# Rescheduling the output-projection slots in the shared extra-PSUM timetable of the pipelined group-norm attention kernel

A Trainium2 kernel in raw Bass, reviewed for correctness before it was run.

## The reference

~~~python
import numpy as np
import jax
import jax.numpy as jnp
def _softmax(x, axis=-1):
    return jax.nn.softmax(x, axis=axis)
def _gelu(x):
    return jax.nn.gelu(x, approximate=True)
def _silu(x):
    return jax.nn.silu(x)
def _sigmoid(x):
    return jax.nn.sigmoid(x)
def _layernorm(x, axis=-1, eps=1e-05):
    m = jnp.mean(x, axis=axis, keepdims=True)
    v = jnp.var(x, axis=axis, keepdims=True)
    return (x - m) / jnp.sqrt(v + eps)
def _scatter_add(tgt, idx, src, axis=0):
    return tgt.at[idx].add(src)
def _segment_sum(src, seg, n):
    return jax.ops.segment_sum(src, seg, n)
kernel_name = 'mk_conv_preact_d1_conv_nchw384_r2_6287c4'
def setup_inputs(seed: int=0):
    np.random.seed(seed)
    _w = jnp.asarray
    def _rec_inputs():
        import jax
        import jax.numpy as jnp
        _gk = jax.random.key(seed)
        x = -0.0001538 + 1 * jax.random.normal(jax.random.fold_in(_gk, 1), (16, 192, 32, 32), jnp.float32)
        return x
    x = _rec_inputs()
    def _L0_conv_setup():
        import jax, jax.numpy as jnp
        import numpy as np
        DIM = 192
        DIM_HEAD = 32
        NUM_HEAD = DIM // DIM_HEAD
        SCALE = DIM_HEAD ** (-0.5)
        key = jax.random.key(seed)
        k1, k2, k3, k4 = jax.random.split(key, 4)
        x = jax.random.normal(k1, (16, DIM, 32, 32), dtype=jnp.float32)
        qkv_w = jax.random.normal(k2, (3 * DIM, DIM), dtype=jnp.float32) * DIM ** (-0.5)
        proj_w = jax.random.normal(k3, (DIM, DIM), dtype=jnp.float32) * DIM ** (-0.5)
        proj_b = jax.random.normal(k4, (DIM,), dtype=jnp.float32) * 0.01
        return {'x': x, 'qkv_w': qkv_w, 'proj_w': proj_w, 'proj_b': proj_b}
    _L0_conv_all = _L0_conv_setup()
    _L0_conv_in = {k: v for k, v in _L0_conv_all.items() if k in ('qkv_w', 'proj_w', 'proj_b')}
    del _L0_conv_all
    return {'x': x, 'L0_conv_qkv_w': _L0_conv_in['qkv_w'], 'L0_conv_proj_w': _L0_conv_in['proj_w'], 'L0_conv_proj_b': _L0_conv_in['proj_b']}
def reference(x, L0_conv_qkv_w, L0_conv_proj_w, L0_conv_proj_b):
    import jax
    import jax.numpy as jnp
    def _L0_conv_ref(x, qkv_w, proj_w, proj_b):
        import jax, jax.numpy as jnp
        import numpy as np
        DIM = 192
        DIM_HEAD = 32
        NUM_HEAD = DIM // DIM_HEAD
        SCALE = DIM_HEAD ** (-0.5)
        B, C, H, W = x.shape
        N = H * W
        xt = x.reshape(B, C, N).transpose(0, 2, 1)
        qkv = jnp.einsum('bnc,oc->bno', xt, qkv_w)
        qkv = qkv.reshape(B, N, 3, NUM_HEAD, DIM_HEAD).transpose(2, 0, 3, 1, 4)
        q, k, v = (qkv[0], qkv[1], qkv[2])
        attn = jnp.einsum('bhnd,bhmd->bhnm', q, k) * SCALE
        attn = jax.nn.softmax(attn, axis=-1)
        out = jnp.einsum('bhnm,bhmd->bhnd', attn, v)
        out = out.transpose(0, 2, 1, 3).reshape(B, N, C)
        out = jnp.einsum('bnc,oc->bno', out, proj_w) + proj_b
        return out.transpose(0, 2, 1).reshape(B, C, H, W)
    def _gn(v, G=32, eps=1e-05):
        B_, C_, H_, W_ = v.shape
        g = v.reshape(B_, G, C_ // G, H_, W_)
        m = jnp.mean(g, axis=(2, 3, 4), keepdims=True)
        s = jnp.var(g, axis=(2, 3, 4), keepdims=True)
        return ((g - m) / jnp.sqrt(s + eps)).reshape(v.shape)
    def _ln_c(v, eps=1e-06):
        m = jnp.mean(v, axis=1, keepdims=True)
        s = jnp.var(v, axis=1, keepdims=True)
        return (v - m) / jnp.sqrt(s + eps)
    def _ln_t(v, eps=1e-05):
        m = jnp.mean(v, axis=-1, keepdims=True)
        s = jnp.var(v, axis=-1, keepdims=True)
        return (v - m) / jnp.sqrt(s + eps)
    def _to_tokens(v):
        B_, C_, H_, W_ = v.shape
        return v.reshape(B_, C_, H_ * W_).transpose(0, 2, 1)
    def _from_tokens(t, like):
        B_, C_, H_, W_ = like.shape
        return t.transpose(0, 2, 1).reshape(B_, C_, H_, W_)
    x = x + _L0_conv_ref(_gn(x), L0_conv_qkv_w, L0_conv_proj_w, L0_conv_proj_b)
    return x
_drawn_inputs = setup_inputs
def setup_inputs(seed=0):
    import zlib
    import numpy as np
    out = dict(_drawn_inputs(seed))
    spreads = {}
    factors = {'L0_conv_proj_b': 6.007}
    for name, (base, spread) in spreads.items():
        noise = np.random.default_rng([zlib.crc32(name.encode()), seed]).standard_normal(out[name].shape)
        drawn = base * np.exp(spread * noise) if base else spread * noise
        out[name] = jnp.asarray(drawn.astype(out[name].dtype))
    for name, factor in factors.items():
        out[name] = (out[name] * factor).astype(out[name].dtype)
    return out
~~~

## The kernel before

This version passed the check below.

Parts that the change does not touch are left out, as marked.

~~~python
from contextlib import ExitStack
from math import sqrt
import numpy as np
import concourse.bass as bass
from concourse import mybir
F32 = mybir.dt.float32
F16 = mybir.dt.float16
ALU = mybir.AluOpType
ACT = mybir.ActivationFunctionType
AX_X = mybir.AxisListType.X
BATCH = 16
C = 192
H = W = 32
N = H * W
HEADS = 6
D = C // HEADS
GROUPS = 32
GROUP = C // GROUPS
EPS = 1e-5
SCALE = D ** -0.5
P = 128
HALF = 512
HALVES = N // HALF
TILES = N // P
PAIRS = HEADS // 2
SLOTS = PAIRS * TILES
CB = C - P
SCORE_UNITS = 4
SCORE_BANKS = 2
MAX_BANKS = 3
MAX_UNITS = SCORE_UNITS * SLOTS // MAX_BANKS
RING = 4
PAIR_RING = 4
OM = C // 2
STACK = 3 * D
SHIFTED = STACK + 2
SHIFT = 2.0 ** 15
LIMIT = 8192.0
XHAT_MAX = sqrt(GROUP * N)
PROJ_LIMIT = 64.0
LEAD = 12
SHIFT_SLOTS = {5: 1, 13: 2, 21: 0}
STATS_AT = ((16, 1), (16, 3), (17, 1), (17, 3))
AGGREGATE_AT = (20, 2)
MEAN_SLOT, VAR_SLOT = 0, 2
XHAT_AT = ((3, 3), (4, 1), (5, 3), (6, 1), (6, 3), (7, 3), (9, 1), (9, 3))
XLO_SLOTS = (8, 10)
QK_FIRST_SLOTS = (12, 13, 14, 15, 16, 17)
QK_SECOND_SLOTS = (17, 19, 22)
V_SECOND_SLOTS = (14, 15, 18, 20)
V_SLOTS = (7, 8, 11, 22)
QK_SLOTS = (12, 16, 19)
QK_LATE_SLOTS = (3, 4, 6)
PROJ_SLOTS = (14, 15, 18, 20)
STACK_SLOTS = {7: 0, 9: 1, 11: 2}
LOAD_SLOT = 10
HEADS_TAKEN = TILES
SUMS_TAKEN = TILES + 5
SUMS_SPREAD = TILES + 6
INVERTED = TILES + 7
INV_SPREAD = TILES + 8
DIVIDED = TILES + 9
MOVED = (23, 20, 20)
QUAD = 4
QUAD_ADDED = QUAD + 2
QUAD_COUNTED = QUAD + 5
COUNT_UNIT, HEADS_UNIT, SUMS_UNIT = 3, 2, 3
STATS = 9
XHAT = 8
LO = 2
MOVE = 16
ATTN_MOVES = 4
STACK_MOVES = 6
class Step:
    def __init__(self, b, at, extras):
        self.b = b
        self.parity = at % 2
        self.attend = 0 <= at < BATCH
        self.follow = 0 <= at + 1 < BATCH
        self.project_in = 0 <= at + 2 < BATCH
        self.take_stats = 0 <= at + 3 < BATCH
        self.tail = 0 <= at - 1 < BATCH
        self.qk_slots = {-2: QK_FIRST_SLOTS, -1: QK_SECOND_SLOTS}.get(at, QK_SLOTS)
        self.v_slots = V_SECOND_SLOTS if at == -1 else V_SLOTS
        self.late = at >= 0 and self.follow
        self.extras = extras
    def extra(self, s):
        if s in SHIFT_SLOTS and (self.follow if SHIFT_SLOTS[s] == 0 else self.attend):
            return "shift", SHIFT_SLOTS[s]
        if self.project_in and s in (MEAN_SLOT, VAR_SLOT):
            return ("mean", 0) if s == MEAN_SLOT else ("var", 0)
        if self.follow and s in self.v_slots:
            return "v", self.v_slots.index(s)
        if self.project_in and s in self.qk_slots:
            return "qk", self.qk_slots.index(s)
        if self.late and s in QK_LATE_SLOTS:
            return "qk", len(QK_SLOTS) + QK_LATE_SLOTS.index(s)
        if self.tail and s in PROJ_SLOTS:
            return "proj", PROJ_SLOTS.index(s)
        return None
    def maxed(self, s):
        if s < SLOTS - LEAD:
            return (self.b, self.parity, s + LEAD) if self.attend else None
        return (self.b + 1, 1 - self.parity, s + LEAD - SLOTS) if self.follow else None
    def shifted(self, pair):
        return (self.b + 1, 1 - self.parity) if pair == 0 else (self.b, self.parity)
    def made(self, i):
        return (self.b + 2, self.parity) if i < len(self.qk_slots) else (self.b + 1, 1 - self.parity)
    def ordinal(self, slot):
        return self.extras + sum(self.extra(s) is not None for s in range(slot))
    def due(self, s, offset, every):
        at = s - offset
        if at % every == 0 and at >= 0 and self.attend:
            return [(self.b, self.parity, at // every)]
        if at % every == 0 and -SLOTS <= at < 0 and self.tail:
            return [(self.b - 1, 1 - self.parity, (at + SLOTS) // every)]
        return []
    def moved(self, s):
        return [x for p in range(PAIRS) for x in self.due(s, MOVED[p], TILES) if x[2] == p]
SPREAD = 4 * HALF // P
SETUP = 19
LOOP_FIRST, LOOP_END = 1, 13
def run_steps(eng, step):
    extras = 0
    for at in range(-3, LOOP_FIRST):
        st = Step(at, at, extras)
        step(st)
        extras = st.ordinal(SLOTS)
    per = Step(LOOP_FIRST, LOOP_FIRST, 0).ordinal(SLOTS)
    with eng.Fori(0, (LOOP_END - LOOP_FIRST) // 2) as i:
        for k in range(2):
            step(Step(2 * i + (LOOP_FIRST + k), LOOP_FIRST + k, 2 * per * i + (extras + per * k)))
    extras += per * (LOOP_END - LOOP_FIRST)
    for at in range(LOOP_END, BATCH + 1):
        st = Step(at, at, extras)
        step(st)
        extras = st.ordinal(SLOTS)
def due(count):
    return not isinstance(count, int) or count > 0
def group_norm_attention(nc, x, qkv_wT, proj_wT, proj_b, group_mean, identity, out):
    with ExitStack() as ctx:
        def sb(name, shape, dt):
            return ctx.enter_context(nc.sbuf_tensor(name, shape, dt))
        def psum(name, shape):
            return ctx.enter_context(nc.psum_tensor(name, shape, F32))
        def sem(name):
            return ctx.enter_context(nc.semaphore(name))
        scores_ps = psum("scores_ps", [P, SCORE_BANKS, HALF])
        max_ps = psum("max_ps", [P, MAX_BANKS, HALF])
        extra_ps = psum("extra_ps", [P, HALF])
        heads_ps = psum("heads_ps", [P, HALF])
        sums_ps = psum("sums_ps", [P, HALF])
        q_stack = sb("q_stack", [P, 2, HEADS, N], F16)
        k_stack = sb("k_stack", [P, 2, HEADS, N], F16)
        v_sb = sb("v_sb", [P, 2, TILES, C], F32)
        probs = sb("probs", [P, 2, RING, N], F32)
        prob_pairs = sb("prob_pairs", [P, 2, PAIR_RING, N], F32)
        xhat_a_hi = sb("xhat_a_hi", [P, 2, N], F16)
        xhat_a_lo = sb("xhat_a_lo", [P, 2, N], F16)
        xhat_b = sb("xhat_b", [P, 2, N], F16)
        xhat = sb("xhat", [P, 2, N], F32)
        x_sb = sb("x_sb", [P, 2, N], F32)
        qk_hi = sb("qk_hi", [P, 3, N], F16)
        qk_lo = sb("qk_lo", [P, 3, N], F16)
        heads_sb = sb("heads_sb", [P, 2, HALF], F32)
        sums_sb = sb("sums_sb", [P, HALF], F32)
        sums_spread = sb("sums_spread", [P, SPREAD], F32)
        inv_spread = sb("inv_spread", [P, SPREAD], F32)
        inv_rows = nc.dram_tensor("inv_rows", (4, HALF), F32, kind="Internal").ap()
        inv_sb = sb("inv_sb", [P, HALF], F32)
        heads_out = sb("heads_out", [P, HALF], F32)
        heads_hi = sb("heads_hi", [P, HALF], F16)
        heads_lo = sb("heads_lo", [P, HALF], F16)
        attn_a_hi = sb("attn_a_hi", [P, N], F16)
        attn_a_lo = sb("attn_a_lo", [P, N], F16)
        attn_b = sb("attn_b", [P, N], F16)
        x_res = sb("x_res", [OM, 2, N], F32)
        projected = sb("projected", [OM, 2, HALF], F32)
        w_f32 = prob_pairs[:, 0, 0:2, 0:3 * C]
        wp_f32 = prob_pairs[:, 0, 2:4, 0:C]
        w_abs = prob_pairs[:, 1, 0:2, 0:3 * C]
        wp_abs = prob_pairs[:, 1, 2:4, 0:C]
        w_hi = sb("w_hi", [P, 2, 3 * C], F16)
        w_lo = sb("w_lo", [P, 2, 3 * C], F16)
        wp_hi = sb("wp_hi", [P, 2, C], F16)
        wp_lo = sb("wp_lo", [P, 2, C], F16)
        bias = sb("bias", [OM, 2], F32)
        mean_a = sb("mean_a", [P, 2, P], F32)
        mean_b = sb("mean_b", [CB, 2, P], F32)
        ident = sb("ident", [P, P], F32)
        ones = sb("ones", [P, P], F32)
        l1_max = sb("l1_max", [P, 4], F32)
        unscale = sb("unscale", [P, 4], F32)
        rescale = sb("rescale", [P, 4], F32)
        proj_unscale = sb("proj_unscale", [P, 1], F32)
        exp_scale = sb("exp_scale", [P, 1], F32)
        half_stats = sb("half_stats", [P, 2, HALVES, 6], F32)
        chan_stats = sb("chan_stats", [P, 2, 2], F32)
        neg_mu = sb("neg_mu", [P, 2], F32)
        mu_off = sb("mu_off", [P, 2], F32)
        mu_off2 = sb("mu_off2", [P, 2], F32)
        chan_var = sb("chan_var", [P, 2], F32)
        var_eps = sb("var_eps", [P, 2], F32)
        minus_half = sb("minus_half", [P, 2], F32)
        rstd = sb("rstd", [P, 2], F32)
        neg_mu_rstd = sb("neg_mu_rstd", [P, 2], F32)
        half_max = sb("half_max", [P, 2, TILES, HALVES], F32)
        neg_max = sb("neg_max", [P, 2 * TILES], F32)
        shift_rows = sb("shift_rows", [2 * TILES, 2, P], F16)
        const_loaded = sem("const_loaded")
        setup = sem("setup")
        l1_ready = sem("l1_ready")
        shift_set = sem("shift_set")
        x_loaded = sem("x_loaded")
        stats_step = sem("stats_step")
        halves_seen = sem("halves_seen")
        rstd_step = sem("rstd_step")
        xhat_ready = sem("xhat_ready")
        xlo_ready = sem("xlo_ready")
        max_filled = [sem(f"max_filled{i}") for i in range(MAX_BANKS)]
        max_read = [sem(f"max_read{i}") for i in range(MAX_BANKS)]
        extra_filled = sem("extra_filled")
        extra_freed = sem("extra_freed")
        qk_hi_ready = sem("qk_hi_ready")
        stacked = [sem(f"stacked{p}") for p in range(PAIRS)]
        neg_max_ready = sem("neg_max_ready")
        shift_step = sem("shift_step")
        shift_moved = sem("shift_moved")
        scores_ready = sem("scores_ready")
        probs_ready = sem("probs_ready")
        pairs_added = sem("pairs_added")
        heads_done = sem("heads_done")
        sums_done = sem("sums_done")
        quads_added = sem("quads_added")
        heads_taken = sem("heads_taken")
        sums_taken = sem("sums_taken")
        sums_spread_out = sem("sums_spread_out")
        inverted = sem("inverted")
        inv_gathered = sem("inv_gathered")
        inv_broadcast = sem("inv_broadcast")
        divided = sem("divided")
        heads_hi_ready = sem("heads_hi_ready")
        heads_lo_ready = sem("heads_lo_ready")
        proj_taken = sem("proj_taken")
        residual_added = sem("residual_added")
        attn_moved = sem("attn_moved")
        res_loaded = sem("res_loaded")
        y_stored = sem("y_stored")
        block = ctx.enter_context(nc.Block())
        @block.sync
        def _(sp):
            sp.dma_start(w_f32[:, 0, :], qkv_wT[0:P, :]).then_inc(const_loaded, MOVE)
            for r in range(2):
                sp.dma_start(w_f32[CB * r:CB * (r + 1), 1, :], qkv_wT[P:C, :]).then_inc(const_loaded, MOVE)
# ... lines 255 to 549 left out
        def _(pool):
            nc.gpsimd.memset(k_stack[STACK:SHIFTED, :, :, :], SHIFT).then_inc(shift_set, 1)
            def step(st):
                for s in range(SLOTS):
# ... lines 554 to 580 left out
                    for j, par, p in st.due(s, DIVIDED + 2, TILES):
                        k = PAIRS * j + p
                        pool.wait_ge(heads_hi_ready, k + 1)
                        nc.gpsimd.tensor_tensor(heads_lo[:, :], heads_out[:, :], heads_hi[:, :],
                                                ALU.subtract).then_inc(heads_lo_ready, 1)
                    if st.tail and s - 1 in PROJ_SLOTS:
                        i = PROJ_SLOTS.index(s - 1)
                        t, half = divmod(i, 2)
                        pool.wait_ge(extra_freed, st.ordinal(s - 1) + 1)
# ... lines 590 to 746 left out
def kernel(x, L0_conv_qkv_w, L0_conv_proj_w, L0_conv_proj_b):
# ... lines 748 to 761 left out
    ins = [nc.dram_tensor(name, a.shape, mybir.dt.from_np(a.dtype), kind="ExternalInput").ap()
           for name, a in arrays.items()]
    out = nc.dram_tensor("out", (BATCH, C, N), F32, kind="ExternalOutput").ap()
# ... lines 765 to 768 left out
~~~

## The change

Each step of the pipeline has 24 slots, and small matmul jobs (statistics, q/k and v projections, shift transposes, output projection) take turns in one PSUM bank, `extra_ps`, at fixed slots. The change moves the last of the four output-projection jobs of the previous batch one slot later, from 20 to 21. That gives the jobs around it more room, while still finishing before pair 0 of the current batch is moved into the attention buffers at slot 23. Ordinals for `extra_filled` and `extra_freed` are derived from the timetable, so they follow the new slot automatically.

~~~diff
--- before.py
+++ after.py
@@ -50,9 +50,9 @@
 V_SECOND_SLOTS = (14, 15, 18, 20)
 V_SLOTS = (7, 8, 11, 22)
 QK_SLOTS = (12, 16, 19)
 QK_LATE_SLOTS = (3, 4, 6)
-PROJ_SLOTS = (14, 15, 18, 20)
+PROJ_SLOTS = (14, 15, 18, 21)
 STACK_SLOTS = {7: 0, 9: 1, 11: 2}
 LOAD_SLOT = 10
 HEADS_TAKEN = TILES
 SUMS_TAKEN = TILES + 5
~~~

## The check

The check is the build for the chip, then a run in the instruction-level simulator with its race detector on. The run must end, and the outputs must be finite and agree with the reference within bounds. The ways it can end:

A. it passes
B. a data race: two accesses to the same memory (SBUF, PSUM or DRAM) that nothing orders, a PSUM bank conflict among them
C. a semaphore race: a wait that different increments can meet, or an increment or clear that is not ordered with a wait and can change what the wait sees
D. deadlock or hang: instructions wait on each other for ever, whether the build finds the cycle, the simulator stops, or the run times out
E. NaN or inf turns up in an output or on the way
F. wrong values: finite, but they differ from the reference by more than the check allows
G. a read of memory that was never written or still holds another tile's data, or an access out of bounds
H. the build refuses the kernel: no space, an operand or instruction that the hardware rules do not allow, or a check of the builder such as low-precision accumulation
I. the chip stops the program with an error

## The review, before the run

**Slot ownership (least trusted).** `extra(s)` returns one job per slot, and the first match wins. The first test is `if s in SHIFT_SLOTS and (self.follow if SHIFT_SLOTS[s] == 0 else self.attend)`, with `SHIFT_SLOTS = {5: 1, 13: 2, 21: 0}`. Slot 21 therefore belongs to `("shift", 0)` whenever `follow` holds. The test `if self.tail and s in PROJ_SLOTS` comes last.

`tail` holds for at = 1..16 and `follow` for at = -1..14. In steps 1..14 both hold, so slot 21 returns the shift and `("proj", 3)` is never returned. Only steps 15 and 16 still run it. Fourteen of the 64 projection jobs vanish: output block t = 1, half = 1 (channels 96..191, tokens 512..1023) of batches 0..13. The old slot 20 collided with nothing in a tail step: V_SLOTS are 7, 8, 11, 22, QK_SLOTS 12, 16, 19 and the late ones 3, 4, 6.

**Ordinals.** `ordinal` counts `self.extra(s) is not None`, so a full step falls from 19 extras to 18. `per` and `extras` are computed from the same function. Every loop trip (at 1..12) has the same set, so `extra_filled` and `extra_freed` stay consistent wherever engines dispatch through `extra()`. The bank protocol itself does not break.

**GpSimd consumer.** It does not ask `extra()`. It tests `if st.tail and s - 1 in PROJ_SLOTS`, so at s = 22 it still handles i = 3. Its wait, `pool.wait_ge(extra_freed, st.ordinal(s - 1) + 1)`, is met by the evacuation of the shift now at ordinal(21). It then adds a `projected` buffer that no job filled for i = 3.

`projected` is `[OM, 2, HALF]`. Whether its middle index is i % 2, half or t, that buffer was written earlier in the same step by i = 1 or i = 2. The read is therefore initialised and finite, but stale. The write it sees is ordered before it by the earlier `extra_freed` counts. The next write should be held by `residual_added`, which GpSimd still raises four times per batch, although that wait is in the omitted text.

**Size of the error.** The wrong block holds x plus another block's projection and bias. The bias is about 0.06 per channel, and the attention part is likely of the same order. The error is then around 0.1 on roughly 22 percent of the outputs. The hi/lo fp16 splitting suggests the bounds are much tighter than that.

**Possible hang.** `proj_taken` is declared, but its uses are not shown. If it is raised once per real projection and something waits for 4 per batch, it reaches only 3 after batch 0. The move of pair 0 at slot 23 is one candidate for such a wait. The waiter would then block, or be released late by the next batch's count. The visible consumer waits on `extra_freed` instead, which suggests that projection evacuations signal there. This is the main rival outcome.

**Attention buffers.** The move of pair 0 (`MOVED[0]` = 23) overwrites attn rows read by the previous batch's projections. A projection at 21 would still precede it, and a missing one removes a reader. No new overlap is seen.

**End of step.** GpSimd's s - 1 test reaches slot 22, inside the 24. A store keyed to three or more slots after the projection would fall off the end, but none is shown.

**Other items.** Shapes, dtypes, SBUF and PSUM allocation are untouched, so the build has no new reason to refuse. No path to NaN appears, since stale data is finite. Steps -3..0 have no tail and are unchanged.

A pass would need slot 21 to carry both jobs, and `extra` returns only one. The open question is whether a count stalls first or the run ends with a wrong quarter of each affected batch.

A 2%, B 4%, C 4%, D 31%, E 1%, F 55%, G 2%, H 1%, I 0%.

Forecast: F.

## The result

The version gave wrong values.

~~~text
output 0 (16, 192, 32, 32): relative error 6.818e-02 (under 2e-2 is asked for); farthest at (4, 100, 30, 4): -2.2374563217163086 for -1.5236009359359741
~~~

## The repair

A later version passed the same check. Against the failing version:

~~~diff
--- before.py
+++ after.py
@@ -45,19 +45,21 @@
 MEAN_SLOT, VAR_SLOT = 0, 2
 XHAT_AT = ((3, 3), (4, 1), (5, 3), (6, 1), (6, 3), (7, 3), (9, 1), (9, 3))
 XLO_SLOTS = (8, 10)
 QK_FIRST_SLOTS = (12, 13, 14, 15, 16, 17)
 QK_SECOND_SLOTS = (17, 19, 22)
 V_SECOND_SLOTS = (14, 15, 18, 20)
 V_SLOTS = (7, 8, 11, 22)
 QK_SLOTS = (12, 16, 19)
 QK_LATE_SLOTS = (3, 4, 6)
-PROJ_SLOTS = (14, 15, 18, 21)
+PROJ_SLOTS = (14, 15, 18, 20)
+EXTRA_SLOTS = (*SHIFT_SLOTS, MEAN_SLOT, VAR_SLOT, *V_SLOTS, *QK_SLOTS, *QK_LATE_SLOTS, *PROJ_SLOTS)
+assert len(set(EXTRA_SLOTS)) == len(EXTRA_SLOTS)
 STACK_SLOTS = {7: 0, 9: 1, 11: 2}
 LOAD_SLOT = 10
 HEADS_TAKEN = TILES
 SUMS_TAKEN = TILES + 5
 SUMS_SPREAD = TILES + 6
 INVERTED = TILES + 7
 INV_SPREAD = TILES + 8
 DIVIDED = TILES + 9
 MOVED = (23, 20, 20)
~~~

## Why

**The fault.** `extra(s)` assigns the shared bank `extra_ps` to one job per slot, and the first test that matches wins. The change puts slot 21 in `PROJ_SLOTS`, but 21 is already a key of `SHIFT_SLOTS = {5: 1, 13: 2, 21: 0}`. The shift test is the first line of `extra`, and `if self.tail and s in PROJ_SLOTS` is the last test.

For slot 21 the shift test needs `follow` (`0 <= at + 1 < BATCH`, so at = -1..14). A projection needs `tail` (`0 <= at - 1 < BATCH`, so at = 1..16). Both hold for at = 1..14, where slot 21 returns `("shift", 0)` and `("proj", 3)` is returned by no slot. The loop covers steps 1..12 and builds its flags from at = 1 or 2, where both are true. Steps 13 and 14 are unrolled and collide too. Steps 15 and 16 have no `follow`, so they still return the projection. Job 3 is lost for batches 0..13, which is 14 of 64 projection jobs.

**Why nothing else complained.** `ordinal` counts `self.extra(s) is not None`. A full step falls from 19 jobs to 18, and every count derived from it falls alike. GpSimd does not ask `extra`. It tests `if st.tail and s - 1 in PROJ_SLOTS`, so at s = 22 it still handles i = 3. In a full step 16 jobs precede slot 21, so `pool.wait_ge(extra_freed, st.ordinal(s - 1) + 1)` waits for 17 jobs beyond the step's base. Freeing the shift job meets that wait. Block 3 is then finished without a projection made for it.

**The message.** `divmod(3, 2)` gives t = 1, half = 1, which is channels 96..191 and tokens 512..1023. The farthest element, (4, 100, 30, 4), is batch 4, channel 100, token 30 * 32 + 4 = 964. It lies in that block, and batch 4 is among the affected ones. Its error is -2.2375 + 1.5236, about -0.71.

If the relative error is a ratio of norms, which the message does not say, then 6.818e-02 spread over 14/64 of the output means about 0.0682 / 0.468 = 0.15 of the output's rms inside the bad blocks. That is too small for a lost x, and fits x plus a wrong projection.

**The repair.** `PROJ_SLOTS = (14, 15, 18, 20)` is the cure. Slot 20 belongs to nothing else in a tail step, so all four projections are returned again. `EXTRA_SLOTS` and its `assert` change no instruction. With 21 the tuple has 19 entries and 18 distinct values, so the assert would stop this mistake before the build (not run). It does not list `QK_FIRST_SLOTS`, `QK_SECOND_SLOTS` or `V_SECOND_SLOTS`, so a collision that involves one of those tables would pass it.

**Not settled.** Which bytes block 3 took in place of its projection is not pinned down. Older contents of `projected` are the likely source. No dump of the wrong blocks was made, so the count of 14 rests on the code and on one matching element.

## On a chip

A chip would give wrong values too, because the instruction streams issue no projection for block 3 of batches 0 to 13 and the waits that follow are met by another job. This rests on the printed parts of the kernel's code, which leave out the projection matmuls themselves; no run on a chip is shown.

## The review in hindsight

The forecast was right. The deciding step was reading `extra` as an ordered list of tests: "Slot 21 therefore belongs to `("shift", 0)` whenever `follow` holds." Intersecting `follow` with `tail` then gave steps 1..14, and the review named block t = 1, half = 1 of batches 0..13. The farthest element falls in that block.

It also saw that GpSimd tests `PROJ_SLOTS` directly while `ordinal` goes through `extra`. That explains why the counts agree and the run ends with finite numbers.

One inference was weak: "The hi/lo fp16 splitting suggests the bounds are much tighter than that." The bound was 2e-2 and the error 6.818e-02, a factor of about 3.4. A norm estimate would have served better: 0.1 times the square root of 0.22 is about 0.05 of an output of rms near 1. The 31% on a hang rested on uses of `proj_taken` that could not be checked, so it is no fault.

## What to carry to other kernels

When a job moves in a static timetable that hands a resource to one owner per slot, check the new slot against every other table and walk the dispatch tests in order, for each range of steps where both conditions hold. Derived ordinals do not protect against this: a dropped job shrinks all the counts derived from the same dispatch together, and a consumer that tests the slot table itself can be released by the job that took the slot. Assert that the slots which can be active in one step are distinct, and include the tables for the first steps.
